# A change to a kernel

A Trainium2 kernel in raw Bass. Each change is traced through the code before it is run; then its result is given, and at the end why.

## The inputs

The reference program's inputs, by name, type and shape:

~~~text
x: float32 [32, 32, 512]
itok_B_0_15: int32 [32]
itok_B_8_3872: int32 [32]
L0_cond_weights: float32 [16, 32, 32]
L0_ffn_router_w: float32 [512, 16]
L0_ffn_router_b: float32 [16]
L0_ffn_router_bias: float32 [16]
L0_ffn_ew1: float32 [16, 512, 128]
L0_ffn_eb1: float32 [16, 128]
L0_ffn_ew2: float32 [16, 512, 128]
L0_ffn_eb2: float32 [16, 128]
L0_ffn_ew3: float32 [16, 128, 512]
L0_ffn_eb3: float32 [16, 512]
L0_ffn_sw1: float32 [512, 256]
L0_ffn_sb1: float32 [256]
L0_ffn_sw2: float32 [512, 256]
L0_ffn_sb2: float32 [256]
L0_ffn_sw3: float32 [256, 512]
L0_ffn_sb3: float32 [512]
L1_cond_log_dt: float32 [32]
L1_cond_C: float32 [32, 64, 2]
L1_cond_log_A_real: float32 [32, 64]
L1_cond_A_imag: float32 [32, 64]
L1_cond_D: float32 [32]
L1_ffn_gate_w: float32 [512, 8]
L1_ffn_up_w: float32 [512, 1024]
L1_ffn_down_w: float32 [1024, 512]
L1_ffn_fc1_w: float32 [512, 256]
L1_ffn_fc2_w: float32 [256, 512]
L1_ffn_expert_w: float32 [256, 256]
L1_ffn_ln_gamma: float32 [512]
L1_ffn_ln_beta: float32 [512]
~~~

## The kernel

This version passes the check below. Parts that the changes do not touch are left out, as marked.

~~~python
import math
from contextlib import ExitStack
import concourse.bass as bass
import numpy as np
from concourse import mybir
F32 = mybir.dt.float32
F32R = mybir.dt.float32r
I32 = mybir.dt.int32
U32 = mybir.dt.uint32
ALU = mybir.AluOpType
ACT = mybir.ActivationFunctionType
AX = mybir.AxisListType
P = 128
# ... lines 14 to 20 left out
def adaln_ffn_program(nc, x, cond, length, cond_w, router_w, router_b, router_bias, ew1, eb1, ew2, eb2, ew3, eb3,
                      sw1, sb1, sw2, sb2, sw3, sb3, log_dt, c_param, log_a_real, a_imag, d_param,
                      gate_w, up_w, down_w, fc1_w, fc2_w, expert_w, ln_gamma, ln_beta, out):
    B, C, T = x.shape
    N = B * C
    NT = N // P
    KC = T // P
    BT = P // C
    HALF = N // 2
    TH = NT // 2
    E, _, INTER = ew1.shape
    SH = sw1.shape[1] // INTER
    G = SH + E
# ... lines 34 to 38 left out
    INT1 = up_w.shape[1]
    JC = INT1 // P
    LAT = fc1_w.shape[1]
# ... lines 42 to 47 stand in the diff
    NL = NI + LJ
    HT = C * HN // P
    PAD = P + T
    TS = 24
    TP = 6
    NCG = C // 4
# ... lines 54 to 57 left out
    XGS = 4
    AHEAD = 7
    YOS = 4
# ... lines 61 to 67 stand in the diff
    kpad = nc.dram_tensor("kpad", [C, PAD], F32).ap()
    base = 16512
    cursor = [base]
    def region(size):
        at = cursor[0]
        cursor[0] += size
        return [at]
    def at(reg, name, shape, dt=F32):
        width = int(np.prod(shape[1:])) * 4
        t = nc.alloc_sbuf_tensor_at(name, shape, dt, offset=reg[0])
        reg[0] += (width + 31) // 32 * 32
        return t
    main = region(3 * NT * T * 4)
    acc = at(main, "acc", [P, NT, T])
    ah_at = main[0]
    ah = at(main, "ah", [P, KC, N], F32R)
    al = at(main, "al", [P, KC, N], F32R)
    toep_at = cursor[0]
# ... lines 86 to 88 left out
    exp_reg = region((6 * WCOLS + 8 * HALF) * 4)
# ... lines 90 to 94 left out
    xstage = at(exp_reg, "xstage", [P, 4, T])
    r = [toep_at]
    ew = at(r, "ew", [P, RING, WCOLS])
    assert r[0] >= exp_reg[0]
    exp_reg = list(r)
# ... lines 100 to 105 stand in the diff
    dnraw = at(raw_reg, "dnraw", [P, JC, T])
    r = [ah_at]
    decay = at(r, "decay", [P, HT, NL])
# ... lines 109 to 130 left out
    r = [toep_at]
    ltg = at(r, "ltg", [2 * NE1, 2, HALF])
    latf = at(r, "latf", [P, LC, HALF])
    rscb = at(r, "rscb", [P, 2, HALF])
    assert r[0] <= toep_at + (C - TS) * T * 4
    r = [exp_at + 2 * KC * INT1 * 4]
    m2h = at(r, "m2h", [P, LC, T], F32R)
    m2l = at(r, "m2l", [P, LC, T], F32R)
    fch = at(r, "fch", [P, KC, LAT], F32R)
    fcl = at(r, "fcl", [P, KC, LAT], F32R)
    r = [exp_at]
    uph = at(r, "uph", [P, KC, INT1], F32R)
    upl = at(r, "upl", [P, KC, INT1], F32R)
# ... lines 144 to 150 stand in the diff
    r2 = list(r)
    w1t = at(r, "w1t", [P, NT, E])
    w2t = at(r, "w2t", [P, NT, E])
    w12t = at(r2, "w12t", [P, K, NT, E])
    oh = at(r, "oh", [P, K, NT, E])
# ... lines 156 to 162 stand in the diff
    ones = at(early, "ones", [P, P])
    bstage = at(early, "bstage", [G, 2, P])
    cmp = at(early, "cmp", [P, E, E])
    onep = at(early, "onep", [E, G])
    m18 = at(early, "m18", [G, E])
    r = list(early)
    sstage = at(r, "sstage", [HT, 2, P])
    cstage = at(r, "cstage", [HT, P, 2])
    bsil = at(early, "bsil", [P, 2, P])
    bhid = at(early, "bhid", [P, BHS, P])
    assert r[0] <= early[0]
    r = list(early)
    ewraw = at(r, "ewraw", [P, LC, LAT])
# ... lines 176 to 178 left out
    ltr = at(r, "ltr", [2 * E, 2, HALF])
# ... lines 180 to 200 left out
    small = [cursor[0]]
    ident = at(small, "ident", [P, P])
# ... lines 203 to 210 left out
    ewt = at(small, "ewt", [P, LC, LAT])
    rwraw = at(small, "rwraw", [P, KC, E])
    rwc = at(small, "rwc", [P, KC, 2 * E], F32R)
# ... lines 214 to 219 left out
    gates = at(small, "gates", [P, G, NT])
# ... lines 221 to 223 left out
    desci = at(small, "desci", [P, E], I32)
# ... lines 225 to 227 left out
    eji = at(small, "eji", [1, E], I32)
    slot = at(small, "slot", [P, K, NT])
    sblk = at(small, "sblk", [P, K, NT])
    srem = at(small, "srem", [P, K, NT])
    gk = at(small, "gk", [P, K, NT])
# ... lines 233 to 241 stand in the diff
    mask = at(small, "mask", [P, T])
    spar = at(small, "spar", [P, 4, HT])
    sdt = at(small, "sdt", [P, C])
# ... lines 245 to 247 left out
    lvali = at(small, "lvali", [P, NL], I32)
    lturn = at(small, "lturn", [P, NL])
    halfpi = at(small, "halfpi", [P, 1])
    drow = at(small, "drow", [1, C])
# ... lines 252 to 259 left out
    assert small[0] <= nc.sbuf_usable_end, (small, nc.sbuf_usable_end)
    bank = [nc.alloc_psum_tensor(f"bank{i}", [P, 512], F32) for i in range(8)]
    ctx = ExitStack()
    def sem(name):
        return ctx.enter_context(nc.semaphore(name))
    xrow_out = [sem("xrow_out0"), sem("xrow_out1")]
    xg_in = [sem(f"xg_in{k}") for k in range(XGS)]
    ys_out = [sem(f"ys_out{k}") for k in range(YOS)]
    st_in = [sem(f"st_in{k}") for k in range(4)]
    dyn_in = [sem(f"dyn_in{k}") for k in range(DYN)]
# ... lines 270 to 276 stand in the diff
    toep_in = [sem(f"toep_in{g}") for g in range(5)]
    up_in, dn_in = sem("up_in"), sem("dn_in")
    out_sem = sem("out_sem")
    IDENT, TRI, PLACES, ORDER, LVALS = range(1, 6)
    const_ok = sem("const_ok")
    mixr_done, xst_ok, msk_ok, rank_done, rank_ok, hot_ok, tok_done, tok_ok, eji_ok = (
        sem(s) for s in ("mixr_done", "xst_ok", "msk_ok", "rank_done", "rank_ok", "hot_ok",
                         "tok_done", "tok_ok", "eji_ok"))
    onep_ok, ont_done, ont_ok, bd_done, bd_ok = (sem(s) for s in (
        "onep_ok", "ont_done", "ont_ok", "bd_done", "bd_ok"))
# ... lines 287 to 293 stand in the diff
    soft_in, soft_out, gates_ok, gt_done, gt_ok = (sem(s) for s in (
# ... lines 295 to 301 stand in the diff
        "xt_done", "u_ok", "conv_done", "y_ok", "yt_done", "yh_ok", "yl_ok", "uph_ok", "upl_ok"))
    dnh_ok, dnl_ok, fch_ok, fcl_ok, m2_done, m2h_ok, m2l_ok, resid_ok = (sem(s) for s in (
        "dnh_ok", "dnl_ok", "fch_ok", "fcl_ok", "m2_done", "m2h_ok", "m2l_ok", "resid_ok"))
# ... lines 305 to 307 left out
    lgt_done, lgt_ok = (sem(s) for s in ("lgt_done", "lgt_ok"))
    top_ok, rsc_ok, up_done, rel_ok, sq_ok, sqh_ok, sql_ok = (sem(s) for s in (
        "top_ok", "rsc_ok", "up_done", "rel_ok", "sq_ok", "sqh_ok", "sql_ok"))
    dn_done, lat_done, lath_ok, latl_ok, rt_done, latf_ok, rscb_done, rscb_ok, var_ok = (sem(s) for s in (
        "dn_done", "lat_done", "lath_ok", "latl_ok", "rt_done", "latf_ok", "rscb_done", "rscb_ok", "var_ok"))
    std_ok, nmr_ok, norm_ok, fin_ok = (sem(s) for s in ("std_ok", "nmr_ok", "norm_ok", "fin_ok"))
    def wait(eng, s, v):
        if isinstance(v, int) and v <= 0:
            return
        eng.wait_ge(s, v)
# ... lines 318 to 327 left out
    def weights_in(n):
        if n < RING:
            return ((st_in[0], 96), (st_in[1], 96), (st_in[3], 96), (st_in[2], 48))[n // 4]
# ... lines 331 to 337 left out
    def split3(pe, dst, lhs, rhs, n_k, start=True, stop=True):
        for k in range(n_k):
            (lh, ll), (rh, rl) = lhs(k), rhs(k)
            pe.matmul(dst, lh, rh, start=(start and k == 0), stop=False)
# ... lines 342 to 354 stand in the diff
        for n, src in enumerate((sw1, sw2)):
            sp.dma_start(swraw[:, n, :], src.rearrange("(p k) m -> p (k m)", p=P)).then_inc(sraw_in, 16)
        sp.dma_start(sw3raw[:, :].rearrange("p (s n) -> p s n", s=SH),
                     sw3.rearrange("(s p) n -> p s n", p=P)).then_inc(l1_in, 16)
        sp.dma_start(gwraw[:, :, :], gate_w.rearrange("(k p) e -> p k e", p=P)).then_inc(l1_in, 16)
        sp.wait_ge(b3z_ok, 1)
        sp.dma_start(b3m[0:1, :], sb3.rearrange("(o n) -> o n", o=1)).then_inc(l1_in, 16)
        sp.dma_start(b3m[SH:G, :], eb3).then_inc(l1_in, 16)
        for j in range(BT):
            sp.dma_start(leni[j * B:(j + 1) * B, :], length.rearrange("(b o) -> b o", o=1)).then_inc(len_in, 16)
        sp.dma_start(drow[:, :], d_param.rearrange("(o n) -> o n", o=1)).then_inc(l1_in, 16)
        def static_pair(g, landed):
            dst = ew[:, 2 * g:2 * g + 2, :]
            for src, col in ((ew1, W1), (ew2, W2)):
                sp.dma_start(dst[:, :, col:col + KC * P],
                             src[2 * g:2 * g + 2].rearrange("e (p k) m -> p e (k m)", p=P)).then_inc(landed, 16)
# ... lines 371 to 381 stand in the diff
        sp.wait_ge(c_done, 2 * SH)
        for g in range(4, 6):
            static_pair(g, st_in[3])
        def toeplitz(dst, h0, n, g):
            sp.dma_start(toep[:, dst:dst + n, :],
                         bass.AP(tensor=kpad.tensor, offset=h0 * PAD, ap=[[1, P], [PAD, n], [1, T]]))\
                .then_inc(toep_in[g], 16)
        def load(d):
            n = RING + d
            if n < E:
                w1, w2, w3 = (src[n:n + 1] for src in (ew1, ew2, ew3))
# ... lines 393 to 397 left out
            wait(sp, dyn_in[d % DYN], 48 * (d // DYN))
# ... lines 399 to 416 left out
        for i in range(NT):
            wait(sp, comb_ok, K * (i - YS + 1))
# ... lines 419 to 422 left out
        for dst, src in ((gam, ln_gamma), (bet, ln_beta)):
            sp.dma_start(dst[:, :], bass.AP(tensor=src.tensor, offset=0, ap=[[0, P], [1, T]])).then_inc(ln_in, 16)
        sp.wait_ge(comb_ok, K * NT)
        sp.dma_start(dnraw[:, :, :], down_w.rearrange("(j p) n -> p j n", p=P)).then_inc(dn_in, 16)
        sp.wait_ge(conv_done, (C - TS) // 4)
        toeplitz(0, TS, C - TS, TS // TP)
        for i in range(NT):
            sp.wait_ge(fin_ok, i + 1)
            sp.dma_start(of[i * P:(i + 1) * P, :], acc[:, i, :]).then_inc(out_sem, 16)
        sp.wait_ge(out_sem, 16 * NT)
    @block.gpsimd
    def _(pool):
        steps = [0]
        def link(ins):
# ... lines 437 to 448 stand in the diff
        link(pool.memset(ones[:, :], 1.0))
        pool.affine_select(out=tri[:, :], in_=ones[:, :], compare_op=ALU.is_gt, fill=0.0, base=0,
                           pattern=[[1, P]], channel_multiplier=-1).then_inc(const_ok, 1)
        link(pool.iota(prow[:, :].bitcast(I32), pattern=[[1, P]], base=0, channel_multiplier=0))
        link(pool.tensor_copy(prow[:, :], prow[:, :].bitcast(I32)))
        link(pool.iota(tokf[:, :].bitcast(I32), pattern=[[P, NT]], base=0, channel_multiplier=1))
        link(pool.tensor_copy(tokf[:, :], tokf[:, :].bitcast(I32)))
        pool.tensor_scalar(tokb[:, :], tokf[:, :], -float(N), None, ALU.add).then_inc(const_ok, 1)
        link(pool.iota(desci[:, :], pattern=[[-1, E]], base=E, channel_multiplier=0))
        pool.tensor_copy(desc[:, :], desci[:, :]).then_inc(const_ok, 1)
# ... lines 459 to 476 left out
        pool.tensor_scalar(lturn[:, :], lvals[:, :], 1 / (2 * math.pi), None, ALU.mult).then_inc(const_ok, 1)
        pool.wait_ge(len_in, 16 * BT)
        pool.tensor_copy(lenf[:, :], leni[:, :]).then_inc(lenf_ok, 1)
# ... lines 480 to 483 left out
        def gather(n):
            wait(pool, bx_done, n - XGS + 1)
# ... lines 486 to 535 left out
        for i in range(NT):
            pool.tensor_tensor(acc[:, i, :], acc[:, i, :], bet[:, :], ALU.add).then_inc(resid_ok, 1)
    @block.scalar
# ... lines 539 to 548 stand in the diff
        def x_row(i):
            if i % 2 == 0:
                wait(act, xrow_out[i // 2 % 2], 16 * (i // 4))
# ... lines 552 to 565 stand in the diff
                x_row(i + 1)
            if i == 0:
                act.wait_ge(router_in, 48)
                act.activation(rwc[:, :, 0:E], rwraw[:, :, :], ACT.Copy).then_inc(rw_ok, 1)
                act.wait_ge(s4_in, 64)
                for a in range(2):
                    s = slice(a * HN, (a + 1) * HN)
                    act.activation(sw[s, 1, :], sdt[s, a::2], ACT.Exp).then_inc(exps_ok, 1)
            if i == 1:
                act.wait_ge(tr_done, 1)
                act.activation(spar[:, :, :], bank[7][:, 0:4 * HT].rearrange("p (k h) -> p k h", k=4), ACT.Copy)\
                    .then_inc(spar_ok, 1)
# ... lines 578 to 596 stand in the diff
            wait(act, hid_ok, u - 1)
            act.activation(silu[:, u % 2, :], bank[4 + u % 2][:, :], ACT.Silu, bias=b12[:, 0, u % 2:u % 2 + 1])\
                .then_inc(silu_ok, 1)
# ... lines 600 to 602 left out
        for j in range(2):
            act.wait_ge(gt_done, j + 1)
            act.activation(gt[:, j * HALF:(j + 1) * HALF], bank[4 + j][0:G, :], ACT.Copy).then_inc(gt_ok, 1)
        def x_copy(n):
            act.wait_ge(bx_done, n + 1)
            wait(act, bh_done, n - 1)
            act.activation(xt[:, n % 2, :, :], bank[n % 2][:, :].rearrange("p (k n) -> p k n", k=KC), ACT.Copy)\
                .then_inc(xt_ok, 1)
        act.wait_ge(tr_done, 3)
        x_copy(0)
        x_copy(1)
        for n in range(NB):
# ... lines 615 to 617 left out
            wait(act, bhid_ok, n - 1)
# ... lines 619 to 622 left out
            if n == 1:
                act.wait_ge(l1_in, 16 * 7)
                act.activation(gwc[:, :, 0:NE1], gwraw[:, :, :], ACT.Copy).then_inc(gw_ok, 1)
# ... lines 626 to 637 left out
            if n == 21:
                act.wait_ge(kpad_in, 32)
                act.wait_ge(l1_in, 16 * 7)
                act.activation(sw3h[:, :], sw3raw[:, :], ACT.Copy).then_inc(swh_ok, 1)
            if n in (22, 23):
                q = n - 22
                act.activation(hidh[:, 2 * q:2 * q + 2, :], hid[:, 2 * q:2 * q + 2, :], ACT.Copy).then_inc(hidh_ok, 1)
        for i in range(NT):
            act.wait_ge(xt_done, i + 1)
            act.activation(u_t[:, :, :, BT * i:BT * i + BT].rearrange("p h k b -> p k b h"),
                           bank[i % 4][:, :].rearrange("p (k b h) -> p k b h", k=KC, b=BT), ACT.Copy).then_inc(u_ok, 1)
        act.wait_ge(up_in, 16)
        act.wait_ge(by_done, NB)
        for k in range(KC):
            act.activation(uph[:, k, :], upraw[:, k, :], ACT.Copy).then_inc(uph_ok, 1)
        for g in range(NCG):
            act.wait_ge(yt_done, g + 1)
            act.activation(by_head(ah[:, :, :])[:, :, 4 * g:4 * g + 4],
                           bank[3 + g % 3][:, :].rearrange("p (k h b) -> p k h b", k=KC, h=4), ACT.Copy).then_inc(yh_ok, 1)
            if g >= NCG - 2:
                act.wait_ge(conv_done, TS // 4)
                act.wait_ge(dn_in, 16)
# ... lines 660 to 666 stand in the diff
            act.activation(m2h[:, a, :], bank[6 + a][:, :], ACT.Copy).then_inc(m2h_ok, 1)
        act.activation(fch[:, :, :], fcraw[:, :, :], ACT.Copy).then_inc(fch_ok, 1)
        def std_of(i):
            act.wait_ge(var_ok, i + 1)
            act.activation(std[:, i:i + 1], mv[:, i, 1:2], ACT.Sqrt, bias=epst[:, :]).then_inc(std_ok, 1)
        def normalize(i):
            act.wait_ge(nmr_ok, i + 1)
            wait(act, fin_ok, i - TH + 1)
            act.activation(osum[:, i % TH, :], bank[i % TH][:, :], ACT.Identity, scale=rstd[:, i:i + 1],
                           bias=nmr[:, i:i + 1]).then_inc(norm_ok, 1)
        for q in range(2):
            for j in range(JC):
# ... lines 679 to 681 left out
                if v == JC - 2:
                    act.wait_ge(rscb_done, 1)
                    for k in range(2):
                        act.activation(rscb[:, k, :], bank[6 + k][:, :], ACT.Copy).then_inc(rscb_ok, 1)
                if j == JC - 1:
                    for a in range(LC):
                        act.wait_ge(latf_ok, LC * q + a + 1)
                        act.wait_ge(dnl_ok, JC)
                        wait(act, rt_done, q * TH)
                        act.activation(lath[:, a, :], latf[:, a, :], ACT.Copy).then_inc(lath_ok, 1)
                act.wait_ge(up_done, v + 1)
                wait(act, sq_ok, v - 1)
                act.activation(rel[:, v % 2, :], bank[4 + v % 2][:, :], ACT.Relu).then_inc(rel_ok, 1)
                act.wait_ge(sq_ok, v + 1)
                wait(act, dn_done, (v - 1) * TH)
                act.activation(sqh[:, v % 2, :], sq[:, v % 2, :], ACT.Copy).then_inc(sqh_ok, 1)
# ... lines 698 to 704 left out
            else:
                for i in range(TH, NT):
                    std_of(i)
    @block.vector
    def _(dve):
        steps = [0]
        def link(ins):
            steps[0] += 1
            ins.then_inc(vec_step, 1)
            dve.wait_ge(vec_step, steps[0])
        tt = dve.tensor_tensor
# ... lines 716 to 734 stand in the diff
        dve.wait_ge(rw_ok, 1)
        tt(rwc[:, :, E:2 * E], rwraw[:, :, :], f(rwc[:, :, 0:E]), ALU.subtract).then_inc(rw_ok, 1)
        def split_lo(n):
            dve.wait_ge(swh_ok, n + 1)
# ... lines 739 to 745 stand in the diff
                dve.wait_ge(s4p_ok, DIM)
                dve.tensor_copy(dimh[:, :], sw[:, 3, :]).then_inc(s4v_ok, 1)
                dve.reciprocal(sw[:, 6, :], sw[:, 5, :]).then_inc(s4v_ok, 1)
        split_lo(1)
        def tiles(ap, n):
            return ap.unsqueeze(2).broadcast_to([P, NT, n])
# ... lines 752 to 758 stand in the diff
            link(dve.tensor_reduce(red[:, 0, :], src, AX.X, ALU.max))
            link(tt(tmp, src, tiles(red[:, 0, :], n), ALU.is_equal))
            link(tt(tmp, tmp, rows(desc[:, 0:n], n), ALU.mult))
            link(dve.tensor_reduce(red[:, 1, :], tmp, AX.X, ALU.max))
            link(tt(dst, tmp, tiles(red[:, 1, :], n), ALU.is_equal))
        link(dve.tensor_reduce(red[:, 0, :], sc[:, :, :], AX.X, ALU.max))
        tt(w1t[:, :, :], sc[:, :, :], tiles(red[:, 0, :], E), ALU.subtract).then_inc(soft_in, 1)
# ... lines 766 to 771 left out
        dve.wait_ge(const_ok, ORDER)
# ... lines 773 to 782 left out
        tt(w2t[:, :, :], oh[:, 0, :, :], oh[:, 1, :, :], ALU.add).then_inc(msk_ok, 1)
        dve.wait_ge(msk_ok, 1)
        tt(gates[:, SH:G, :].rearrange("p e i -> p i e"), w2t[:, :, :], sc[:, :, :], ALU.mult).then_inc(gates_ok, 1)
        def add_y(i):
            dve.wait_ge(y_done, i + 1)
            tt(acc[:, i, :], bank[4 + i % 4][:, :], acc[:, i, :], ALU.add).then_inc(y_added, 1)
# ... lines 789 to 795 left out
        dve.wait_ge(rank_done, 1)
# ... lines 797 to 826 left out
        dve.wait_ge(lg_done, 1)
# ... lines 828 to 847 left out
        dve.tensor_scalar(onep[:, :], prow[0:E, 0:G], ejp[0:E, 0:1], None, ALU.is_equal).then_inc(onep_ok, 1)
# ... lines 849 to 857 left out
        def hide_tail():
            dve.wait_ge(lenf_ok, 1)
            link(dve.tensor_scalar(mask[:, :], mask[:, :], lenf[:, 0:1], None, ALU.is_lt))
        def dynamic_bias():
            dve.wait_ge(ont_done, 1)
            dve.tensor_copy(m18[:, :], bank[4][0:G, 0:E]).then_inc(ont_ok, 1)
# ... lines 864 to 873 left out
        def s4_decay():
            dve.wait_ge(c_done, 4)
            dve.wait_ge(const_ok, LVALS)
# ... lines 877 to 907 left out
        def s4_left(dst, a, b, op):
            link(tt(dst[:, :, :], cols(a, LI), ci_k[:, :, 0:LI], ALU.mult))
            link(tt(tmp_k[:, :, :], cols(b, LI), si_k[:, :, 0:LI], ALU.mult))
            tt(dst[:, :, :], dst[:, :, :], tmp_k[:, :, :], op).then_inc(lhs_ok, 1)
            dve.wait_ge(lhs_ok, 1 if dst is lre_k else 2)
# ... lines 913 to 917 left out
        def y_copy(n):
            dve.wait_ge(by_done, n + 1)
            wait(dve, ys_out[n % YOS], 16 * (n // YOS))
            dve.tensor_copy(yout[:, n % YOS, :], bank[6 + n % 2][:, :]).then_inc(yout_ok, 1)
        for n in range(NB):
# ... lines 923 to 925 left out
            wait(dve, by_done, n - BHS + 1)
# ... lines 927 to 984 left out
        def y_lo(g):
            dve.wait_ge(yh_ok, g + 1)
            tt(by_head(al[:, :, :])[:, :, 4 * g:4 * g + 4],
               bank[3 + g % 3][:, :].rearrange("p (k h b) -> p k h b", k=KC, h=4),
               by_head(f(ah[:, :, :]))[:, :, 4 * g:4 * g + 4], ALU.subtract).then_inc(yl_ok, 1)
        for g in range(NCG):
            dve.wait_ge(conv_done, g + 1)
            wait(dve, yt_done, g - 1)
# ... lines 993 to 1000 left out
        dve.wait_ge(lg_done, 2)
        lgv = bank[2][:, 0:NT * 2 * NE1].rearrange("p (i r e) -> p i r e", r=2, e=NE1)
        link(dve.tensor_copy(lg1[:, :, :], lgv[:, :, 1, :]))
        tt(lg1[:, :, :], lgv[:, :, 0, :], lg1[:, :, :], ALU.add).then_inc(top_ok, 1)
# ... lines 1005 to 1013 left out
        def centred(i):
            if i == TH:
                dve.wait_ge(fin_ok, TH)
# ... lines 1017 to 1026 left out
        def finish(i):
# ... lines 1028 to 1033 left out
            tt(acc[:, i, :], o, acc[:, i, :], ALU.add).then_inc(fin_ok, 1)
        for q in range(2):
            for j in range(JC):
                v = q * JC + j
                if j == JC - 1:
                    for a in range(LC):
                        dve.wait_ge(lat_done, LC * q + a + 1)
                        dve.wait_ge(rscb_ok, 2)
                        wait(dve, lath_ok, q * LC)
                        tt(latf[:, a, :], bank[6 + a][:, :], rscb[:, q, :], ALU.mult).then_inc(latf_ok, 1)
                dve.wait_ge(rel_ok, v + 1)
                wait(dve, sqh_ok, v - 1)
                wait(dve, sql_ok, v - 1)
                tt(sq[:, v % 2, :], rel[:, v % 2, :], rel[:, v % 2, :], ALU.mult).then_inc(sq_ok, 1)
                if j == JC - 1:
                    for a in range(LC):
                        dve.wait_ge(lath_ok, LC * q + a + 1)
                        wait(dve, rt_done, q * TH)
                        tt(latl[:, a, :], latf[:, a, :], f(lath[:, a, :]), ALU.subtract).then_inc(latl_ok, 1)
                dve.wait_ge(sqh_ok, v + 1)
                wait(dve, dn_done, (v - 1) * TH)
# ... lines 1055 to 1067 left out
            if q == 0:
                moments(0)
                for i in range(TH):
                    if i + 1 < TH:
                        moments(i + 1)
                    scales(i)
            else:
                for i in range(TH, NT):
                    moments(i)
                    centred(i)
                    scaled(i)
    @block.tensor
    def _(pe):
# ... lines 1081 to 1133 stand in the diff
            for n, sem_done, dst in ((0, a_done, 4 + u % 2), (1, c_done, CBANK[u])):
                pe.wait_ge(swh_ok, n + 1)
# ... lines 1136 to 1141 stand in the diff
                       lambda k: (ah[:, k, tok], al[:, k, tok]), KC).then_inc(sem_done, 1)
        pe.wait_ge(xst_ok, NT)
        shared_products(0)
# ... lines 1145 to 1160 stand in the diff
        pe.wait_ge(silu_ok, 4)
        for j in range(2):
            for i in range(TH):
                mm = pe.transpose(bank[4 + j][0:G, i * P:(i + 1) * P], gates[:, :, j * TH + i], ident[:, :])
# ... lines 1165 to 1172 left out
        def transpose_x(n):
            pe.wait_ge(xg_in[n % XGS], 16 * (n // XGS + 1))
            wait(pe, xt_ok, n - 1)
# ... lines 1176 to 1178 left out
        def block_y(n):
            pe.wait_ge(bhid_ok, n + 1)
            wait(pe, yout_ok, n - 1)
# ... lines 1182 to 1188 left out
        for n in range(NB):
            pe.wait_ge(xt_ok, n + 1)
            pe.wait_ge(*weights_in(n))
            wait(pe, bhid_ok, n - 1)
# ... lines 1193 to 1201 left out
            if n == 0:
                pe.wait_ge(gt_ok, 2)
                pe.wait_ge(onep_ok, 1)
                pe.transpose(bank[4][0:G, 0:E], onep[:, :], ident[0:E, 0:E]).then_inc(ont_done, 1)
# ... lines 1206 to 1210 left out
            if n == 15:
                pe.wait_ge(bd_ok, 1)
                pe.wait_ge(lhs_ok, 2)
                for t in range(HT):
                    dst = bank[4 + t // 8][0:LI, t % 8 * 2 * LJ:(t % 8 + 1) * 2 * LJ]
# ... lines 1216 to 1221 left out
        def y_product(i):
            q = i // TH
            s = slice(i % TH * P, (i % TH + 1) * P)
            dst = bank[4 + i % 4][:, :]
            wait(pe, y_added, i - 3)
# ... lines 1227 to 1239 left out
        for i in range(NT):
# ... lines 1241 to 1243 left out
            wait(pe, u_ok, i - 3)
# ... lines 1245 to 1248 left out
        def conv_group(g):
# ... lines 1250 to 1252 left out
            wait(pe, y_ok, g - 2)
# ... lines 1254 to 1258 left out
        def conv_turn(g):
            pe.wait_ge(y_ok, g + 1)
            wait(pe, yl_ok, g - 2)
# ... lines 1262 to 1278 left out
        for q in range(2):
            logits(gwc, q, bank[q][0:2 * NE1, :]).then_inc(lgt_done, 1)
        def down_tile(v, i):
# ... lines 1282 to 1287 left out
            if j == 0:
                wait(pe, norm_ok, (q - 1) * TH + i + 1)
            split3(pe, bank[i][:, :], lambda k: (sqh[:, v % 2, s], sql[:, v % 2, s]),
                   lambda k: (dnh[:, j, :], dnl[:, j, :]), 1, start=(j == 0), stop=False).then_inc(dn_done, 1)
        def latent(q):
            tok = slice(q * HALF, (q + 1) * HALF)
            pe.wait_ge(fch_ok, 1)
            pe.wait_ge(fcl_ok, 1)
            pe.wait_ge(m2l_ok, LC)
            wait(pe, latf_ok, q * LC)
# ... lines 1298 to 1304 left out
            for a in range(LC):
                s = slice(a * P, (a + 1) * P)
                split3(pe, bank[6 + a][:, :], lambda k: (fch[:, k, s], fcl[:, k, s]),
                       lambda k: (ah[:, k, tok], al[:, k, tok]), KC).then_inc(lat_done, 1)
        pe.wait_ge(uph_ok, KC)
        pe.wait_ge(upl_ok, KC)
        for q in range(2):
            tok = slice(q * HALF, (q + 1) * HALF)
            for j in range(JC):
                v = q * JC + j
                s = slice(j * P, (j + 1) * P)
                wait(pe, rel_ok, v - 1)
                split3(pe, bank[4 + v % 2][:, :], lambda k: (uph[:, k, s], upl[:, k, s]),
                       lambda k: (ah[:, k, tok], al[:, k, tok]), KC).then_inc(up_done, 1)
                if v == 0:
                    pe.wait_ge(lgt_ok, 4)
                    for i in range(NT):
                        mm = pe.transpose(bank[2][:, i * 2 * NE1:(i + 1) * 2 * NE1],
                                          ltg[:, i // TH, i % TH * P:(i % TH + 1) * P], ident[0:2 * NE1, 0:2 * NE1])
                    mm.then_inc(lg_done, 1)
                if j:
                    if v == 1:
                        pe.wait_ge(top_ok, 1)
                    for i in range(TH):
# ... lines 1329 to 1331 left out
            pe.wait_ge(lath_ok, LC * (q + 1))
            pe.wait_ge(latl_ok, LC * (q + 1))
            for i in range(TH):
                down_tile(q * JC + JC - 1, i)
                s = slice(i * P, (i + 1) * P)
                split3(pe, bank[i][:, :], lambda a: (lath[:, a, s], latl[:, a, s]),
                       lambda a: (m2h[:, a, :], m2l[:, a, :]), LC, start=False).then_inc(rt_done, 1)
# ... lines 1339 to 1357 left out
~~~

## The check

Each version is built for the chip and then run in the instruction-level simulator with its race detector on. The run must end, and the outputs must be finite and agree with the reference within bounds. A version can fail by a data race, a semaphore race, a deadlock, NaN or inf, wrong values, a read of memory that it has not written, or a refusal by the build. The simulator fills memory that was never written with NaN and refuses most reads of bytes that still belong to an earlier tile.

## Change 1, to the kernel above

~~~diff
--- before.py
+++ after.py
@@ -42,6 +42,7 @@
     LC = LAT // P
     NE1 = gate_w.shape[1]
     HN = a_imag.shape[1]
+    NCOND = cond_w.shape[0]
     LI = 16
     LJ = T // LI
     NI = LI + 1
@@ -61,7 +62,9 @@
     BHS = 3
     DYN = 4
     RING = 14
-    CBANK = (6, 7, 0, 1)
+    CBANK = (7, 0, 1, 6)
+    ACT_TILES = (1, 3)
+    DVE_TILES = (0, 2, 4, 5, 6, 7)
     assert NB == NSLOT - 1 and INTER == P and SH == 2 and 2 * HN == P and HT == LI and ND < E
     xrow = nc.dram_tensor("xrow", [N, T], F32).ap()
     ytok = nc.dram_tensor("ytok", [N * K, T], F32).ap()
@@ -100,6 +103,8 @@
     hid = at(exp_reg, "hid", [P, 2 * SH, HALF])
     sw3raw = at(exp_reg, "sw3raw", [P, SH * T])
     silu = at(exp_reg, "silu", [P, 2, HALF])
+    r = [toep_at]
+    wraw = at(r, "wraw", [C, NCOND, C])
     raw_at = cursor[0]
     raw_reg = region(2 * KC * INT1 * 4)
     upraw = at(raw_reg, "upraw", [P, KC, INT1])
@@ -144,7 +149,6 @@
     u_t = at(r, "u_t", [P, C, KC, B])
     r = [raw_at]
     wbd = at(r, "wbd", [P, NT, P])
-    wsel = at(r, "wsel", [P, NT, C])
     early = list(r)
     r = [raw_at]
     sc = at(r, "sc", [P, NT, E])
@@ -156,7 +160,7 @@
     rank = at(r, "rank", [P, NT, E])
     pre = at(r, "pre", [P, NT + 1, E])
     nbef = at(r, "nbef", [P, E, E])
-    assert r[0] <= early[0]
+    early = [max(early[0], r[0])]
     before = at(early, "before", [P, E, E])
     blk = at(early, "blk", [P, 3, E])
     tri = at(early, "tri", [P, P])
@@ -233,9 +237,7 @@
     dstx = at(small, "dstx", [P, NSLOT], I32)
     tokb = at(small, "tokb", [P, NT])
     tokx = at(small, "tokx", [P, NSLOT], I32)
-    cidx = at(small, "cidx", [P, NT], I32)
-    condb = at(small, "condb", [P, B], I32)
-    cpart = at(small, "cpart", [P, NT], I32)
+    condr = at(small, "condr", [1, B], I32)
     red = at(small, "red", [P, 2, NT])
     leni = at(small, "leni", [P, 1], I32)
     lenf = at(small, "lenf", [P, 1])
@@ -270,7 +272,7 @@
     sraw_in, swh_ok, swl_ok = sem("sraw_in"), sem("swh_ok"), sem("swl_ok")
     yg_in = [sem(f"yg_in{k}") for k in range(YS)]
     x_in = [sem(f"x_in{i}") for i in range(4)]
-    wsel_in = [sem("wsel_in0"), sem("wsel_in1")]
+    wraw_in, wall_done, wbd2_ok = sem("wraw_in"), sem("wall_done"), sem("wbd2_ok")
     cond_in, bias_in, router_in, s4_in, len_in, ew_in = (sem(s) for s in (
         "cond_in", "bias_in", "router_in", "s4_in", "len_in", "ew_in"))
     l1_in, ln_in, kz_in, kpad_in = (sem(s) for s in ("l1_in", "ln_in", "kz_in", "kpad_in"))
@@ -287,7 +289,7 @@
     bx_done, xt_ok, bh_done, bsil_ok, bhid_ok, by_done, yout_ok, comb_ok = (
         sem(s) for s in ("bx_done", "xt_ok", "bh_done", "bsil_ok", "bhid_ok", "by_done", "yout_ok", "comb_ok"))
     pool_step, vec_step = sem("pool_step"), sem("vec_step")
-    cidx_ok, wbd_ok, mix_done, ah_ok, al_ok = (sem(s) for s in ("cidx_ok", "wbd_ok", "mix_done", "ah_ok", "al_ok"))
+    wbd_ok, mix_done, ah_ok, al_ok = (sem(s) for s in ("wbd_ok", "mix_done", "ah_ok", "al_ok"))
     rw_ok, gw_ok, tr_done, spar_ok, lg_done = (sem(s) for s in ("rw_ok", "gw_ok", "tr_done", "spar_ok", "lg_done"))
     a_done, c_done, y_done = sem("a_done"), sem("c_done"), sem("y_done")
     silu_ok, hid_ok, hidh_ok, hidl_ok, y_added = (sem(s) for s in ("silu_ok", "hid_ok", "hidh_ok", "hidl_ok", "y_added"))
@@ -295,7 +297,7 @@
         "soft_in", "soft_out", "gates_ok", "gt_done", "gt_ok"))
     exps_ok, s4p_ok, s4a_ok, s4v_ok, lhs_ok, k_done, kout_ok = (sem(s) for s in (
         "exps_ok", "s4p_ok", "s4a_ok", "s4v_ok", "lhs_ok", "k_done", "kout_ok"))
-    cpart_ok, lenf_ok, b3z_ok = (sem(s) for s in ("cpart_ok", "lenf_ok", "b3z_ok"))
+    lenf_ok, b3z_ok = (sem(s) for s in ("lenf_ok", "b3z_ok"))
     warm_ok = sem("warm_ok")
     b12_ok, ewt_ok = sem("b12_ok"), sem("ewt_ok")
     xt_done, u_ok, conv_done, y_ok, yt_done, yh_ok, yl_ok, uph_ok, upl_ok = (sem(s) for s in (
@@ -342,13 +344,27 @@
             pe.matmul(dst, lh, rl, start=False, stop=False)
             mm = pe.matmul(dst, ll, rh, start=False, stop=(stop and k == n_k - 1))
         return mm
+    def picked_matrices(eng, i):
+        _, conds = nc.values_load_multi_w_load_instructions(condr[0:1, i * BT:(i + 1) * BT], engines=[eng.engine],
+                                                            min_val=0, max_val=NCOND - 1)
+        return conds
+    def matrix(b, k):
+        return bank[6][b * C:(b + 1) * C, :].rearrange("p (k d) -> p k d", d=C)[:, bass.ds(k, 1), :]
+    def diagonal(i, b):
+        return wbd[b * C:(b + 1) * C, i:i + 1, b * C:(b + 1) * C]
     block = ctx.enter_context(nc.Block())
     @block.sync
     def _(sp):
-        sp.dma_start(condb[:, :], bass.AP(tensor=cond.tensor, offset=0, ap=[[0, P], [1, B]])).then_inc(cond_in, 16)
+        def bcast(src, n):
+            return bass.AP(tensor=src.tensor, offset=0, ap=[[0, P], [1, n]])
+        sp.dma_start(condr[:, :], cond.rearrange("(o b) -> o b", o=1)).then_inc(cond_in, 16)
         for j in range(4):
             sp.dma_start(acc[:, 2 * j:2 * j + 2, :],
                          xf[2 * j * P:(2 * j + 2) * P, :].rearrange("(i p) t -> p i t", p=P)).then_inc(x_in[j], 16)
+        sp.dma_start(sstage[:, 0, :], log_a_real.rearrange("(t a) n -> t (a n)", a=2)).then_inc(s4_in, 16)
+        sp.dma_start(sstage[:, 1, :], a_imag.rearrange("(t a) n -> t (a n)", a=2)).then_inc(s4_in, 16)
+        sp.dma_start(cstage[:, :, :], c_param.rearrange("(t a) n c -> t (a n) c", a=2)).then_inc(s4_in, 16)
+        sp.dma_start(sdt[:, :], bcast(log_dt, C)).then_inc(s4_in, 16)
         for k, (sb_, eb_) in enumerate(((sb1, eb1), (sb2, eb2))):
             sp.dma_start(bstage[0:SH, k, :], sb_.rearrange("(s p) -> s p", p=P)).then_inc(bias_in, 16)
             sp.dma_start(bstage[SH:G, k, :], eb_).then_inc(bias_in, 16)
@@ -371,11 +387,10 @@
             sp.dma_start(dst[:, :, W3], ew3[2 * g:2 * g + 2].rearrange("e p n -> p e n")).then_inc(landed, 16)
         sp.wait_ge(tr_done, 1)
         sp.dma_start(ewraw[:, :, :], expert_w.rearrange("(a p) m -> p a m", p=P)).then_inc(ew_in, 16)
-        sp.wait_ge(tr_done, 2)
+        for g in range(4):
+            static_pair(g, st_in[g // 2])
         for par in range(2):
             sp.wait_ge(xrow_out[par], 16 * NT // 4)
-        for g in range(4):
-            static_pair(g, st_in[g // 2])
         static_pair(6, st_in[2])
         sp.dma_start(fcraw[:, :, :], fc1_w.rearrange("(k p) l -> p k l", p=P)).then_inc(l1_in, 16)
         sp.dma_start(fc2raw[:, :, :], fc2_w.rearrange("(a p) n -> p a n", p=P)).then_inc(l1_in, 16)
@@ -437,12 +452,6 @@
             steps[0] += 1
             ins.then_inc(pool_step, 1)
             pool.wait_ge(pool_step, steps[0])
-        pool.iota(cpart[:, :], pattern=[[0, NT]], base=0, channel_multiplier=1).then_inc(cpart_ok, 1)
-        pool.wait_ge(cidx_ok, 1)
-        for i in range(NT):
-            pool.indirect_dma_start(wsel[:, i, :], None, cond_w.rearrange("k c d -> (k c) d"),
-                                    bass.IndirectOffsetOnAxis(ap=cidx[:, i:i + 1].bitcast(U32), axis=0))\
-                .then_inc(wsel_in[int(i >= 2)], 16)
         link(pool.memset(ident[:, :], 0.0))
         pool.affine_select(out=ident[:, :], in_=ident[:, :], compare_op=ALU.not_equal, fill=1.0, base=0,
                            pattern=[[-1, P]], channel_multiplier=1).then_inc(const_ok, 1)
@@ -539,10 +548,7 @@
     def _(act):
         def bcast(src, n):
             return bass.AP(tensor=src.tensor, offset=0, ap=[[0, P], [1, n]])
-        act.dma_start(sstage[:, 0, :], log_a_real.rearrange("(t a) n -> t (a n)", a=2)).then_inc(s4_in, 16)
-        act.dma_start(sstage[:, 1, :], a_imag.rearrange("(t a) n -> t (a n)", a=2)).then_inc(s4_in, 16)
-        act.dma_start(cstage[:, :, :], c_param.rearrange("(t a) n c -> t (a n) c", a=2)).then_inc(s4_in, 16)
-        act.dma_start(sdt[:, :], bcast(log_dt, C)).then_inc(s4_in, 16)
+        act.dma_start(wraw[:, :, :], cond_w.rearrange("k c d -> c k d")).then_inc(wraw_in, 16)
         act.dma_start(rwraw[:, :, :], router_w.rearrange("(p k) e -> p k e", p=P)).then_inc(router_in, 16)
         act.dma_start(rb[:, 0, :], bcast(router_b, E)).then_inc(router_in, 16)
         act.dma_start(rb[:, 1, :], bcast(router_bias, E)).then_inc(router_in, 16)
@@ -552,14 +558,25 @@
             act.wait_ge(mixr_done, i + 1)
             wait(act, mix_done, i - 3)
             act.activation(xstage[:, i % 4, :].rearrange("p (k q) -> p k q", k=KC),
-                           bank[(2 * i + 1) % 8][:, :].rearrange("p (q k) -> p k q", k=KC), ACT.Copy).then_inc(xst_ok, 1)
+                           bank[2 * (i % 3) + 1][:, :].rearrange("p (q k) -> p k q", k=KC), ACT.Copy).then_inc(xst_ok, 1)
             if i % 2:
                 act.wait_ge(xst_ok, i + 1)
                 act.dma_start(xrow[(i - 1) * P:(i + 1) * P, :].rearrange("(i p) t -> p i t", p=P),
                               xstage[:, i % 4 - 1:i % 4 + 1, :]).then_inc(xrow_out[i // 2 % 2], 16)
+        def ltr_copy(p):
+            act.wait_ge(lgt_done, p + 1)
+            s = slice(p % 2 * HALF // 2, (p % 2 + 1) * HALF // 2)
+            act.activation(ltr[:, p // 2, s], bank[6 + p // 2][0:2 * E, s], ACT.Copy).then_inc(lgt_ok, 1)
         def split_hi(n):
             act.wait_ge(sraw_in, 32)
             act.activation(swh[:, n, :], swraw[:, n, :], ACT.Copy).then_inc(swh_ok, 1)
+        act.wait_ge(cond_in, 16)
+        act_conds = [(i, picked_matrices(act, i)) for i in ACT_TILES]
+        act.wait_ge(wall_done, 1)
+        act.wait_ge(wbd_ok, 1)
+        for i, conds in act_conds:
+            for b in range(BT):
+                act.activation(diagonal(i, b), matrix(b, conds[b]), ACT.Copy).then_inc(wbd2_ok, 1)
         x_row(0)
         for i in range(NT):
             if i + 1 < NT:
@@ -578,19 +595,20 @@
                 act.wait_ge(spar_ok, 1)
                 act.activation(sw[:, 0, :], spar[:, 0, :], ACT.Exp).then_inc(exps_ok, 1)
             act.wait_ge(mix_done, i + 1)
-            act.activation(ah[:, :, i * P:(i + 1) * P], bank[2 * i % 8][:, :].rearrange("p (k n) -> p k n", k=KC), ACT.Copy)\
+            act.activation(ah[:, :, i * P:(i + 1) * P], bank[2 * (i % 3)][:, :].rearrange("p (k n) -> p k n", k=KC), ACT.Copy)\
                 .then_inc(ah_ok, 1)
+            if i >= 4 and i % 2 == 0:
+                ltr_copy(i // 2 - 2)
             if i in (4, 6):
                 split_hi(i // 2 - 2)
-        for q in range(2):
-            act.wait_ge(lgt_done, q + 1)
-            act.activation(ltr[:, q, :], bank[q][0:2 * E, :], ACT.Copy).then_inc(lgt_ok, 1)
+        ltr_copy(2)
+        ltr_copy(3)
         act.wait_ge(tr_done, 2)
         act.activation(b12[:, :, :], bank[3][:, 0:2 * G].rearrange("p (k g) -> p k g", k=2), ACT.Copy).then_inc(b12_ok, 1)
         act.wait_ge(soft_in, 1)
         act.activation(w1t[:, :, :], w1t[:, :, :], ACT.Exp).then_inc(soft_out, 1)
         act.wait_ge(tr_done, 3)
-        act.activation(ewt[:, :, :], bank[7][:, 0:LC * LAT].rearrange("p (a l) -> p a l", a=LC), ACT.Copy)\
+        act.activation(ewt[:, :, :], bank[0][:, 0:LC * LAT].rearrange("p (a l) -> p a l", a=LC), ACT.Copy)\
             .then_inc(ewt_ok, 1)
         def shared_silu(u):
             act.wait_ge(a_done, u + 1)
@@ -660,7 +678,7 @@
                 for j in range((g - NCG + 2) * JC // 2, (g - NCG + 3) * JC // 2):
                     act.activation(dnh[:, j, :], dnraw[:, j, :], ACT.Copy).then_inc(dnh_ok, 1)
         for q in range(2):
-            act.wait_ge(lgt_done, 2 + q + 1)
+            act.wait_ge(lgt_done, NT // 2 + q + 1)
             act.activation(ltg[:, q, :], bank[q][0:2 * NE1, :], ACT.Copy).then_inc(lgt_ok, 1)
         for a in range(LC):
             act.wait_ge(m2_done, a + 1)
@@ -716,19 +734,14 @@
         dve.memset(warm[:, :], 0.0).then_inc(warm_ok, 1)
         dve.memset(gates[:, 0:SH, :], 1.0).then_inc(gates_ok, 1)
         dve.memset(b3m[:, :], 0.0).then_inc(b3z_ok, 1)
-        link(dve.memset(wbd[:, :, :], 0.0))
-        dve.wait_ge(cpart_ok, 1)
-        link(dve.tensor_scalar(cpart[:, :], cpart[:, :], C - 1, None, ALU.bitwise_and))
+        dve.memset(wbd[:, :, :], 0.0).then_inc(wbd_ok, 1)
+        dve.wait_ge(wbd_ok, 1)
         dve.wait_ge(cond_in, 16)
-        for b in range(BT):
-            s = slice(b * C, (b + 1) * C)
-            link(dve.tensor_scalar(cidx[s, :], condb[s, b::BT], C, None, ALU.mult))
-        tt(cidx[:, :], cidx[:, :], cpart[:, :], ALU.add).then_inc(cidx_ok, 1)
-        for g, (lo, hi) in enumerate(((0, 2), (2, NT))):
-            dve.wait_ge(wsel_in[g], 16 * (hi - lo))
+        dve_conds = [(i, picked_matrices(dve, i)) for i in DVE_TILES]
+        dve.wait_ge(wall_done, 1)
+        for i, conds in dve_conds:
             for b in range(BT):
-                s = slice(b * C, (b + 1) * C)
-                dve.tensor_copy(wbd[s, lo:hi, s], wsel[s, lo:hi, :]).then_inc(wbd_ok, 1)
+                dve.tensor_copy(diagonal(i, b), matrix(b, conds[b])).then_inc(wbd_ok, 1)
         dve.wait_ge(const_ok, PLACES)
         link(tt(before[:, :, :], prow[:, 0:E].unsqueeze(1).broadcast_to([P, E, E]),
                 prow[:, 0:E].unsqueeze(2).broadcast_to([P, E, E]), ALU.is_lt))
@@ -739,7 +752,7 @@
             tt(swl[:, n, :], swraw[:, n, :], f(swh[:, n, :]), ALU.subtract).then_inc(swl_ok, 1)
         for i in range(NT):
             dve.wait_ge(ah_ok, i + 1)
-            tt(al[:, :, i * P:(i + 1) * P], bank[2 * i % 8][:, :].rearrange("p (k n) -> p k n", k=KC),
+            tt(al[:, :, i * P:(i + 1) * P], bank[2 * (i % 3)][:, :].rearrange("p (k n) -> p k n", k=KC),
                f(ah[:, :, i * P:(i + 1) * P]), ALU.subtract).then_inc(al_ok, 1)
             if i == 5:
                 split_lo(0)
@@ -752,7 +765,7 @@
         def rows(ap, n):
             return ap.unsqueeze(1).broadcast_to([P, NT, n])
         dve.wait_ge(lg_done, 1)
-        lgv = bank[2][:, 0:NT * 2 * E].rearrange("p (i r e) -> p i r e", r=2, e=E)
+        lgv = bank[6][:, 0:NT * 2 * E].rearrange("p (i r e) -> p i r e", r=2, e=E)
         link(tt(sc[:, :, :], lgv[:, :, 1, :], rows(rb[:, 0, :], E), ALU.add))
         link(tt(sc[:, :, :], lgv[:, :, 0, :], sc[:, :, :], ALU.add))
         def first_max(dst, src, tmp, n):
@@ -1081,53 +1094,81 @@
         pe.wait_ge(warm_ok, 1)
         for _ in range(WARM):
             pe.matmul(bank[7][:, :], warm[:, 0:P], warm[:, :], start=True, stop=True)
+        pe.wait_ge(const_ok, IDENT)
+        pe.wait_ge(wraw_in, 16)
+        for b in range(BT):
+            mm = pe.matmul(bank[6][b * C:(b + 1) * C, :], ident[0:C, 0:C], wraw[:, :, :].rearrange("c k d -> c (k d)"),
+                           start=True, stop=True)
+        mm.then_inc(wall_done, 1)
         def transpose_mixed(i):
             pe.wait_ge(xst_ok, i + 1)
-            wait(pe, al_ok, i - 3)
+            wait(pe, al_ok, i - 2)
             for k in range(KC):
-                mm = pe.transpose(bank[2 * i % 8][:, k * P:(k + 1) * P], xstage[:, i % 4, k * P:(k + 1) * P], ident[:, :])
+                mm = pe.transpose(bank[2 * (i % 3)][:, k * P:(k + 1) * P], xstage[:, i % 4, k * P:(k + 1) * P], ident[:, :])
             mm.then_inc(mix_done, 1)
+        def router_logits(p):
+            n = P * 2
+            tok = slice(p * n, (p + 1) * n)
+            dst = bank[6 + p // 2][0:2 * E, p % 2 * n:(p % 2 + 1) * n]
+            if p == 0:
+                pe.wait_ge(wbd_ok, 1 + BT * len(DVE_TILES))
+                pe.wait_ge(rw_ok, 2)
+            if p == 2:
+                pe.wait_ge(spar_ok, 1)
+            pe.wait_ge(ah_ok, 2 * p + 2)
+            pe.wait_ge(al_ok, 2 * p + 2)
+            for k in range(KC):
+                for part in (ah, al):
+                    mm = pe.matmul(dst, rwc[:, k, :], part[:, k, tok],
+                                   start=(k == 0 and part is ah), stop=(k == KC - 1 and part is al))
+            mm.then_inc(lgt_done, 1)
         for i in range(NT):
             if i == 2:
                 pe.wait_ge(s4_in, 64)
                 for k, src in enumerate((sstage[:, 0, :], sstage[:, 1, :], cstage[:, :, 0], cstage[:, :, 1])):
                     mm = pe.transpose(bank[7][:, k * HT:(k + 1) * HT], src, ident[0:HT, 0:HT])
                 mm.then_inc(tr_done, 1)
-            if i == 3:
-                pe.wait_ge(spar_ok, 1)
-            pe.wait_ge(wbd_ok, BT if i < 2 else 2 * BT)
+            if i in ACT_TILES:
+                pe.wait_ge(wbd2_ok, BT * (ACT_TILES.index(i) + 1))
+            else:
+                pe.wait_ge(wbd_ok, 1 + BT * (DVE_TILES.index(i) + 1))
             pe.wait_ge(x_in[i // 2], 16)
-            wait(pe, xst_ok, i - 3)
-            pe.matmul(bank[(2 * i + 1) % 8][:, :], wbd[:, i, :], acc[:, i, :], start=True, stop=True)\
+            wait(pe, xst_ok, i - 2)
+            pe.matmul(bank[2 * (i % 3) + 1][:, :], wbd[:, i, :], acc[:, i, :], start=True, stop=True)\
                 .then_inc(mixr_done, 1)
-            if i == 0:
-                pe.wait_ge(const_ok, IDENT)
-            else:
+            if i:
                 transpose_mixed(i - 1)
+            if i >= 4 and i % 2 == 0:
+                router_logits(i // 2 - 2)
         transpose_mixed(NT - 1)
+        router_logits(2)
+        pe.wait_ge(bias_in, 64)
+        for k in range(2):
+            mm = pe.transpose(bank[3][:, k * G:(k + 1) * G], bstage[:, k, :], ident[0:G, 0:G])
+        mm.then_inc(tr_done, 1)
+        def logits_back(p):
+            pe.wait_ge(lgt_ok, p + 1)
+            for i in range(2 * p, 2 * p + 2):
+                mm = pe.transpose(bank[6][:, i * 2 * E:(i + 1) * 2 * E], ltr[:, i // TH, i % TH * P:(i % TH + 1) * P],
+                                  ident[0:2 * E, 0:2 * E])
+            return mm
+        logits_back(0)
+        logits_back(1)
+        router_logits(3)
+        logits_back(2)
+        logits_back(3).then_inc(lg_done, 1)
         def logits(w, q, dst):
             for k in range(KC):
                 for part in (ah, al):
                     mm = pe.matmul(dst, w[:, k, :], part[:, k, q * HALF:(q + 1) * HALF],
                                    start=(k == 0 and part is ah), stop=(k == KC - 1 and part is al))
             return mm
-        pe.wait_ge(rw_ok, 2)
-        for q in range(2):
-            wait(pe, ah_ok, (q + 1) * TH)
-            wait(pe, al_ok, (q + 1) * TH)
-            if q == 0:
-                pe.wait_ge(al_ok, TH + 1)
-            pe.wait_ge(xst_ok, NT)
-            logits(rwc, q, bank[q][0:2 * E, :]).then_inc(lgt_done, 1)
-        pe.wait_ge(bias_in, 64)
-        for k in range(2):
-            mm = pe.transpose(bank[3][:, k * G:(k + 1) * G], bstage[:, k, :], ident[0:G, 0:G])
-        mm.then_inc(tr_done, 1)
-        pe.wait_ge(lgt_ok, 2)
-        for i in range(NT):
-            mm = pe.transpose(bank[2][:, i * 2 * E:(i + 1) * 2 * E], ltr[:, i // TH, i % TH * P:(i % TH + 1) * P],
-                              ident[0:2 * E, 0:2 * E])
-        mm.then_inc(lg_done, 1)
+        def rank_products():
+            pe.wait_ge(const_ok, TRI)
+            pe.wait_ge(msk_ok, 1)
+            wm = w2t[:, :, :].rearrange("p i e -> p (i e)")
+            pe.matmul(bank[2][:, 0:NT * E], tri[:, :], wm, start=True, stop=True)
+            pe.matmul(bank[2][:, NT * E:2 * NT * E], ones[:, :], wm, start=True, stop=True).then_inc(rank_done, 1)
         def shared_products(u):
             tok = slice(u // 2 * HALF, (u // 2 + 1) * HALF)
             part = u % 2
@@ -1136,6 +1177,10 @@
                 pe.wait_ge(swl_ok, n + 1)
                 if n == 0:
                     wait(pe, silu_ok, u - 1)
+                if n == 1 and u == 3:
+                    pe.wait_ge(soft_in, 1)
+                if n == 1 and u == 1:
+                    rank_products()
                 split3(pe, bank[dst][:, :],
                        lambda k: (swh[:, n, k * SH * P + part * P:k * SH * P + (part + 1) * P],
                                   swl[:, n, k * SH * P + part * P:k * SH * P + (part + 1) * P]),
@@ -1145,16 +1190,11 @@
         pe.wait_ge(ew_in, 16)
         for m in range(LC):
             for l in range(LC):
-                mm = pe.transpose(bank[7][:, m * LAT + l * P:m * LAT + (l + 1) * P],
+                mm = pe.transpose(bank[0][:, m * LAT + l * P:m * LAT + (l + 1) * P],
                                   ewraw[:, l, m * P:(m + 1) * P], ident[:, :])
         mm.then_inc(tr_done, 1)
         pe.wait_ge(ewt_ok, 1)
         shared_products(1)
-        pe.wait_ge(const_ok, TRI)
-        pe.wait_ge(msk_ok, 1)
-        wm = w2t[:, :, :].rearrange("p i e -> p (i e)")
-        pe.matmul(bank[2][:, 0:NT * E], tri[:, :], wm, start=True, stop=True)
-        pe.matmul(bank[2][:, NT * E:2 * NT * E], ones[:, :], wm, start=True, stop=True).then_inc(rank_done, 1)
         shared_products(2)
         shared_products(3)
         pe.wait_ge(gates_ok, 2)
~~~

### Trace

1. Hunks in order.
 - NCOND is added; CBANK becomes (7,0,1,6); ACT_TILES and DVE_TILES are named.
 - `wraw` [C,NCOND,C] is placed at `toep_at`; `wsel` goes; `early` starts at a maximum.
 - `cidx`, `condb`, `cpart` give way to `condr` [1,B].
 - Semaphores: `wraw_in`, `wall_done`, `wbd2_ok` in; `wsel_in`, `cidx_ok`, `cpart_ok` out.
 - Helpers `picked_matrices`, `matrix` (bank 6), `diagonal` (wbd).
 - Sync queue: S4 loads move here; the `tr_done` 2 wait goes; static pairs 0 to 3 come before the `xrow_out` waits.
 - Pool: iota and indirect gathers go.
 - ACT: `wraw` load, wbd copies, `ltr_copy(p)` four times, mix banks `2*(i%3)` and `+1`, `ewt` from bank 0, the ltg wait at `NT // 2 + q + 1`.
 - DVE: memset counts on `wbd_ok`, wbd copies, logits read from bank 6.
 - PE: matrix broadcast to bank 6, `router_logits(p)`, `logits_back(p)`, `rank_products` moved, bank 0 for `ewt`.

2. Sizes. `2 * HN == P` gives HN 64; `HT == LI` with HT = C*HN/P gives C 32 and BT 4. The full-bank rearranges give KC 4, T 512, HALF 512, N 1024, NT 8, TH 4. Bank 6 viewed with `d=C` has 16 matrices, so the broadcast matmul fits if NCOND is 16. `NT * 2 * E` within 512 columns requires E at most 32.

3. Are the wbd counts right? The memset makes `wbd_ok` 1, and DVE then adds 4 per tile. Tile 0 waits 1+4 = 5, tile 2 waits 9, tile 7 (index 5) waits 25. ACT gives 4 and 8 for tiles 1 and 3. ACT waits `wbd_ok` 1 before its copies, so the zero fill comes first. `condr` is covered by `cond_in` 16 on both engines. The counts close.

4. Operands: ident and wraw are both F32, K is 32 from partition 0, and outputs begin at 0, 32, 64, 96, which are legal column tiles. The copies go from PSUM quadrant b to SBUF quadrant b on ACT and DVE, which may both read PSUM. The two engines read bank 6 with no order between them once `wall_done` is 1. The Trainium skill's PSUM page states that two engines on one bank and quadrant collide, reads included. This is an open hazard on the chip; whether the check counts two reads is not shown.

5. Does `wraw` get overwritten by `ew` slot 0 too early? Pair 0 follows `sp.wait_ge(tr_done, 1)`, whose increment is a PE transpose at i = 2, behind the wall matmuls. The Trainium skill's TensorE page says matmuls complete in program order. This closes.

6. Static pair 6 lost `sp.wait_ge(tr_done, 2)`. WCOLS is 1536 if W1, W2, W3 are packed (3 × 512), 6144 bytes per slot. The exp region is `6 * WCOLS` plus 8*HALF, so slots 8 to 13 lie in it, and `assert r[0] >= exp_reg[0]` places xstage below the ring's end. So xstage lies under some slot of 8 to 13; its exact place depends on lines left out. Pairs 4 and 5 wait `c_done`, which is after the mixing on PE. Pair 6 now waits only for the `xrow_out` DMAs. The last of them was issued after `xst_ok` 8, and ACT had then seen `mix_done` 6, so transposes of tiles 6 and 7 may still read xstage slots 2 and 3. If xstage lies under slots 12 and 13, as the kept `xrow_out` wait suggests, this is a race. Not provable from printed lines alone.

7. Mix banks. Tile i uses banks 2*(i%3) and that plus one, so reuse distance is 3. The mix matmul waits `xst_ok` i-2: tile 3 waits 1, so tile 0's odd bank has been read. `transpose_mixed(3)` waits `al_ok` 1, so tile 0's even bank has been read by DVE, which itself followed ACT's `ah_ok`. Closed.

8. Bank 6 during routing. `router_logits(0)` waits `wbd_ok` 25, and tile 3 already required `wbd2_ok` 8, so all matrices were read. `router_logits(1)` writes columns 256 to 511 of bank 6. May `ltr_copy(0)` still read columns 0 to 255? PE has seen `xst_ok` 6 by way of `transpose_mixed(5)`, and ACT gives that in `x_row(5)`, in its trip i = 4, before `ltr_copy(0)`. `al_ok` 4 is earlier still. Nothing makes PE wait for `lgt_ok` 1. PE writing and ACT reading one bank and the same quadrants are unordered: a bank conflict under the PSUM page. `router_logits(3)` against `ltr_copy(2)` in bank 7 has the same shape, as `logits_back(1)` only needs `lgt_ok` 2.

9. `spar` in bank 7: `router_logits(2)` waits `spar_ok` 1 before clearing it. Bank 6 logits: `lg_done` follows `lgt_ok` 4, and pair p lands at columns 4E*p, so at most 256 columns are held by the first two pairs. Closed. CBANK 6 for u = 3 waits `soft_in` 1, after DVE's logit reads. Closed.

10. Do all users of `lgt_done` and `lgt_ok` follow the new counts? Before, ltr gave `lgt_ok` 2 and ltg gave two more, total 4. Now `ltr_copy` runs for p = 0 to 3, so `lgt_ok` is 4 before any ltg copy. ACT's wait was moved from `2 + q + 1` to `NT // 2 + q + 1`, which is 5 and 6 and matches the PE count. The unchanged PE lines are `if v == 0:` / `pe.wait_ge(lgt_ok, 4)`, followed by transposes reading `ltg[:, i // TH, ...]`. They need 6.

11. Does another wait cover it? Before that point PE prints `uph_ok` KC and `upl_ok` KC. ACT issues the uph copies before the ltg copies, so that count says nothing about ltg. `rel_ok` at v = 0 is not waited on. The `m2l_ok` and `fch_ok` waits sit in `latent`, whose call is in lines left out after this point. For the ltg copies, ACT waits `lgt_done` 5 and 6 and then writes `ltg`; the PE read of `ltg` has no printed edge from either write. This is an unordered write and read of SBUF on every schedule. The up products in between only give time, not order.

12. Same pattern, remaining counters: `tr_done` still rises 1, 2, 3 (S4, bias, ewt), and ACT's waits of 2 and 3 match. The third group writes bank 0 after shared product 0, while ACT's last mix read of bank 0 is tile 6, waited through `al_ok` 8. Closed. No cyclic wait was found: `logits_back(0)` needs `lgt_ok` 1, given by ACT at i = 4 without later PE work.

13. Weighing: the stale `lgt_ok` 4 leaves ltg's ACT write and PE read unordered and is the firmest finding. Steps 6 and 8 add earlier candidates of the same class: an unguarded xstage overwrite and bank 6 and 7 conflicts. All point to a data race; wrong values would only be what the same race yields if the detector were silent. The forecast is failure by a data race.

Verdict before the run: it fails with a data race (chance of passing: 4 in 100).

### Result

The version failed with a data race.

~~~text
PsumBankConflict: PSUM bank conflict (core 0): Activation READ(bank6) and the earlier DVE READ(bank6) both use PSUM bank 6, partitions 0-31, and nothing orders them: the earlier instruction is DVE instruction #5 and engine Activation is only synchronized with DVE instructions through #4.
Prior Instruction I-1812 : DVE TensorCopy out=[dt.float32@wbd_93_set:[[1024, 32], [1, 32]]] in=[dt.float32@bank6_set:R[DVE_tmp_1817][[512, 32], [1, 32]]]  update:S[wbd_ok]++1
Current Instruction I-1039 : ACT Activation out=[dt.float32@wbd_93_set+128:[[1024, 32], [1, 32]]] in=[dt.float32@bank6_set:R[Activation_tmp_1037][[512, 32], [1, 32]], 0, 1, 0] func=ActivationFunctionType.Copy  update:S[wbd2_ok]++1
~~~

## Trying a fix

Step 4 found this fault: I-1812, DVE instruction #5, and ACT's I-1039 both read bank 6, partitions 0-31, unordered. A second matrix copy in bank 7 separates them. Steps 6, 8 and 10 justify the other waits; `logits_back(0)` against `ltr_copy(1)` needs one too.

~~~diff
--- before.py
+++ after.py
@@ -349,6 +349,6 @@
                                                             min_val=0, max_val=NCOND - 1)
         return conds
-    def matrix(b, k):
-        return bank[6][b * C:(b + 1) * C, :].rearrange("p (k d) -> p k d", d=C)[:, bass.ds(k, 1), :]
+    def matrix(m, b, k):
+        return bank[m][b * C:(b + 1) * C, :].rearrange("p (k d) -> p k d", d=C)[:, bass.ds(k, 1), :]
     def diagonal(i, b):
         return wbd[b * C:(b + 1) * C, i:i + 1, b * C:(b + 1) * C]
@@ -392,4 +392,5 @@
         for par in range(2):
             sp.wait_ge(xrow_out[par], 16 * NT // 4)
+        sp.wait_ge(mix_done, NT)
         static_pair(6, st_in[2])
         sp.dma_start(fcraw[:, :, :], fc1_w.rearrange("(k p) l -> p k l", p=P)).then_inc(l1_in, 16)
@@ -577,5 +578,5 @@
         for i, conds in act_conds:
             for b in range(BT):
-                act.activation(diagonal(i, b), matrix(b, conds[b]), ACT.Copy).then_inc(wbd2_ok, 1)
+                act.activation(diagonal(i, b), matrix(7, b, conds[b]), ACT.Copy).then_inc(wbd2_ok, 1)
         x_row(0)
         for i in range(NT):
@@ -742,5 +743,5 @@
         for i, conds in dve_conds:
             for b in range(BT):
-                dve.tensor_copy(diagonal(i, b), matrix(b, conds[b])).then_inc(wbd_ok, 1)
+                dve.tensor_copy(diagonal(i, b), matrix(6, b, conds[b])).then_inc(wbd_ok, 1)
         dve.wait_ge(const_ok, PLACES)
         link(tt(before[:, :, :], prow[:, 0:E].unsqueeze(1).broadcast_to([P, E, E]),
@@ -1097,7 +1098,8 @@
         pe.wait_ge(const_ok, IDENT)
         pe.wait_ge(wraw_in, 16)
-        for b in range(BT):
-            mm = pe.matmul(bank[6][b * C:(b + 1) * C, :], ident[0:C, 0:C], wraw[:, :, :].rearrange("c k d -> c (k d)"),
-                           start=True, stop=True)
+        for m in (6, 7):
+            for b in range(BT):
+                mm = pe.matmul(bank[m][b * C:(b + 1) * C, :], ident[0:C, 0:C],
+                               wraw[:, :, :].rearrange("c k d -> c (k d)"), start=True, stop=True)
         mm.then_inc(wall_done, 1)
         def transpose_mixed(i):
@@ -1116,4 +1118,6 @@
             if p == 2:
                 pe.wait_ge(spar_ok, 1)
+            if p % 2:
+                pe.wait_ge(lgt_ok, p)
             pe.wait_ge(ah_ok, 2 * p + 2)
             pe.wait_ge(al_ok, 2 * p + 2)
@@ -1126,4 +1130,5 @@
             if i == 2:
                 pe.wait_ge(s4_in, 64)
+                pe.wait_ge(wbd2_ok, BT * len(ACT_TILES))
                 for k, src in enumerate((sstage[:, 0, :], sstage[:, 1, :], cstage[:, :, 0], cstage[:, :, 1])):
                     mm = pe.transpose(bank[7][:, k * HT:(k + 1) * HT], src, ident[0:HT, 0:HT])
@@ -1148,5 +1153,5 @@
         mm.then_inc(tr_done, 1)
         def logits_back(p):
-            pe.wait_ge(lgt_ok, p + 1)
+            pe.wait_ge(lgt_ok, max(p + 1, 2))
             for i in range(2 * p, 2 * p + 2):
                 mm = pe.transpose(bank[6][:, i * 2 * E:(i + 1) * 2 * E], ltr[:, i // TH, i % TH * P:(i % TH + 1) * P],
@@ -1358,5 +1363,5 @@
                        lambda k: (ah[:, k, tok], al[:, k, tok]), KC).then_inc(up_done, 1)
                 if v == 0:
-                    pe.wait_ge(lgt_ok, 4)
+                    pe.wait_ge(lgt_ok, NT // 2 + 2)
                     for i in range(NT):
                         mm = pe.transpose(bank[2][:, i * 2 * NE1:(i + 1) * 2 * NE1],
~~~

Each engine now reads its own bank of matrices, and PE overwrites bank 7 only after `wbd2_ok` 8. The waits for `lgt_ok` 1, 2, 3 and 6 name ACT copies that need no later PE work, and `mix_done` 8 needs nothing from pair 6, so no cycle appears. What remains is risk from left-out lines: bank order after the new `CBANK`, or another space shared by the earlier static pairs. A pass is somewhat more likely than not. Chance of passing: 72 in 100.

The patched version passed the check.

The run confirms that the reported conflict is gone; the patched version was not run on a chip. The patch cures the fault and keeps both copying engines, at the price of four more matmuls, and it gives up any overlap of `router_logits(1)` with `ltr_copy(0)`. Making ACT wait for `wbd_ok` 25 would also serve. "Steps 6, 8 and 10 justify the other waits" omits `wbd2_ok`. The `mix_done` hunk guesses at left-out placement; no added wait was tested alone.

## Why change 1 failed

The deciding rule is in the Trainium skill's PSUM page, and the message confirms that the check applies it: two engines on one bank and quadrant conflict, reads against reads included. A chip would be harmed if the reads overlap: the page reports an error status and wrong data for colliding reads. The earlier passing kernel filled `wbd` from `wsel` in SBUF, on DVE alone, so it had no such pair.

The trace in hindsight. The right outcome rested mainly on another cause: step 13 calls the stale `lgt_ok` 4 "the firmest finding". Step 4 had the reported pair but left it open, and step 13 omits it; the message settles that the check counts two reads.

Step 9 is false where it ends "Closed." for the bank 6 logits: in the failing version `logits_back(0)` needs only `lgt_ok` 1, so its PE writes to bank 6 are unordered with `ltr_copy(1)` reading that bank (not run). The patched version waits `max(p + 1, 2)` there.

The findings of steps 6, 8 and 11 were not run as failures; step 6 rests on unprinted placement, step 11 partly on left-out lines. The patched version adds an order for each.

To carry over. When a change lets two of TensorE, ScalarE and VectorE use one PSUM bank and quadrant, check that something orders each pair of their accesses; by the PSUM page two reads are such a pair too. A semaphore that covers only an earlier memset does not order the copies that follow it.
